# A change to a kernel

A Trainium2 kernel in raw Bass. Each change is traced through the code before it is run; then its result is given, and at the end why.

## The inputs

From the reference program:

~~~python
kernel_name = 'mk_conv_preact_d2_conv_nchw256_49dd4a'
_drawn_inputs = setup_inputs
def setup_inputs(seed: int = 0):
    np.random.seed(seed)
    _w = jnp.asarray
    def _rec_inputs():
        import jax
        import jax.numpy as jnp
        _gk = jax.random.key(seed)
        x = -0.0002023 + 1 * jax.random.normal(jax.random.fold_in(_gk, 1), (8, 256, 56, 56), jnp.float32)
        return x
    x = _rec_inputs()
    def _L0_conv_setup():
        import jax, jax.numpy as jnp
        import numpy as np
        KH, KW = (3, 3)
        PAD = 1
        STRIDE = 1
        IN_CH, OUT_CH = (256, 256)
        SPARSITY = 0.9
        key = jax.random.key(seed)
        kx, kw, km = jax.random.split(key, 3)
        x = jax.random.normal(kx, (8, IN_CH, 56, 56), dtype=jnp.float32)
        in_feats = IN_CH * KH * KW
        w_dense = jax.random.normal(kw, (OUT_CH, in_feats), dtype=jnp.float32) * 0.05
        mask = (jax.random.uniform(km, (OUT_CH, in_feats)) > SPARSITY).astype(jnp.float32)
        weight = w_dense * mask
        return {'x': x, 'weight': weight}
    _L0_conv_all = _L0_conv_setup()
    _L0_conv_in = {k: v for k, v in _L0_conv_all.items() if k in ('weight', )}
    del _L0_conv_all
    def _L1_conv_setup():
        import jax, jax.numpy as jnp
        from jax import lax
        import numpy as np
        WS = 4
        DIM = 8
        HEADS = 32
        TOT = 256
        CIN = 256
        COUT = 256
        NS = 1
        BN_EPS = 1e-05
        def _avg_pool5(x):
            s = lax.reduce_window(x, 0.0, lax.add, (1, 1, 5, 5), (1, 1, 1, 1), [(0, 0), (0, 0), (2, 2), (2, 2)])
            return s / 25.0
        key = jax.random.key(seed)
        k0, k1, k2 = jax.random.split(key, 3)
        B, H, W = (4, 192, 192)
        x = jax.random.normal(k0, (B, CIN, H, W), jnp.float32)
        qkv_w = jax.random.normal(k1, (3 * TOT, CIN), jnp.float32) * 0.02
        proj_w = jax.random.normal(k2, (COUT, TOT * (1 + NS)), jnp.float32) * 0.02
        bn_gamma = jnp.ones((COUT,), jnp.float32)
        bn_beta = jnp.zeros((COUT,), jnp.float32)
        bn_mean = jnp.zeros((COUT,), jnp.float32)
        bn_var = jnp.ones((COUT,), jnp.float32)
        return {'x': x, 'qkv_w': qkv_w, 'proj_w': proj_w, 'bn_gamma': bn_gamma, 'bn_beta': bn_beta, 'bn_mean': bn_mean, 'bn_var': bn_var}
    _L1_conv_all = _L1_conv_setup()
    _L1_conv_in = {k: v for k, v in _L1_conv_all.items() if k in ('qkv_w', 'proj_w', 'bn_gamma', 'bn_beta', 'bn_mean', 'bn_var', )}
    del _L1_conv_all
    return {
        "x": x,
        "L0_conv_weight": _L0_conv_in["weight"],
        "L1_conv_qkv_w": _L1_conv_in["qkv_w"],
        "L1_conv_proj_w": _L1_conv_in["proj_w"],
        "L1_conv_bn_gamma": _L1_conv_in["bn_gamma"],
        "L1_conv_bn_beta": _L1_conv_in["bn_beta"],
        "L1_conv_bn_mean": _L1_conv_in["bn_mean"],
        "L1_conv_bn_var": _L1_conv_in["bn_var"],
    }
def setup_inputs(seed=0):
    import zlib
    import numpy as np
    out = dict(_drawn_inputs(seed))
    spreads = {'L1_conv_bn_gamma': (1.0, 0.6),
     'L1_conv_bn_beta': (0.0, 0.1),
     'L1_conv_bn_mean': (0.0, 0.1),
     'L1_conv_bn_var': (1.0, 0.6)}
    factors = {}
    for name, (base, spread) in spreads.items():
        noise = np.random.default_rng([zlib.crc32(name.encode()), seed]).standard_normal(out[name].shape)
        drawn = base * np.exp(spread * noise) if base else spread * noise
        out[name] = jnp.asarray(drawn.astype(out[name].dtype))
    for name, factor in factors.items():
        out[name] = (out[name] * factor).astype(out[name].dtype)
    return out
~~~

## The kernel

This version passes the check below. Parts that the changes do not touch are left out, as marked.

~~~python
import numpy as np
import concourse.bass as bass
from concourse import mybir
from contextlib import ExitStack
F32 = mybir.dt.float32
F32R = mybir.dt.float32r
ALU = mybir.AluOpType
ACT = mybir.ActivationFunctionType
AXIS = mybir.AxisListType
B, C, H, W = 8, 256, 56, 56
P = 128
KT = C // P
MT = C // P
HW = H * W
TAPS = 3
PADW = W + 2
PRODUCTS = (1, 2, 0, 3)
FIRST_PRODUCTS = (0, 3, 1, 2)
TAP_SCALE = (1.0, 0.5, 0.5, 1.0)
PARTS = ((0, 0), (0, 1), (1, 0))
PAIRS = W // 2
CONV_H = 14
CONV_CHUNKS = H // CONV_H
CONV_IN = CONV_H + 2
CONV_N = CONV_H * PAIRS
CONV_D = KT * CONV_IN * PAIRS
CONV_STEPS = CONV_CHUNKS * len(PRODUCTS)
ALL_STEPS = B * CONV_STEPS
XP_STEPS = 2 * CONV_CHUNKS - 1
TAPS_K = KT * TAPS * C
WS = 4
TOK = WS * WS
WIN_PER_ROW = W // WS
ROWS = H // WS
ROW_TOK = WIN_PER_ROW * TOK
NWIN = 8
TT = NWIN * TOK
WINDOWS = ROWS * WIN_PER_ROW
TILES = -(-WINDOWS // NWIN)
CHUNKS = 7
CHUNK = HW // CHUNKS
FIRST_PARTS = ((0, 4), (4, CHUNKS))
DIM = 8
G = 2 * C // P
QUADS = P // 32
HEADS_Q = 32 // DIM
PLACES = 4
QW = HEADS_Q * (DIM + 1)
HEADS_B = G * HEADS_Q
SLOTS = NWIN + 1
GN_GROUP = C // 32
GN_EPS = 1e-5
BN_EPS = 1e-5
DEN_EPS = 1e-15
POOL_SCALE = 1.0 / 25.0
HEAD_ROWS = ROWS - 2
HEAD = HEAD_ROWS * ROW_TOK
DMA = 16
SET_UP = 5
WARM_GROUP_NORM, WARM_FIRST_TILE, WARM_TILE, WARM_START = 4, 16, 12, 22
CONSTS = 10
BANK_Q = 0
BANK_KV = 1
BANK_O = 2
BANK_A = 4
BANK_G = 2
BANK_IDLE = 3
BANK_C = ((4, 5), (6, 7))
def conv_bank(v, mt):
    c, kk = v // len(PRODUCTS) % CONV_CHUNKS, v % len(PRODUCTS)
    if v < CONV_STEPS:
        return BANK_C[kk % 2][mt]
    if (c, kk) == (0, len(PRODUCTS) - 1):
        return (BANK_O, BANK_Q)[mt]
    if (c, kk) == (1, 0):
        return (BANK_KV, BANK_C[0][1])[mt]
    return BANK_C[kk % 2][mt]
def product_of(v):
    return (FIRST_PRODUCTS if v < len(PRODUCTS) else PRODUCTS)[v % len(PRODUCTS)]
def tile_units(t):
    return 2 if (t + 1) * NWIN <= WINDOWS else 1
def parts_of_tile(t):
    first, end = t * NWIN, min((t + 1) * NWIN, WINDOWS)
    while first < end:
        row, col = divmod(first, WIN_PER_ROW)
        n = min(end - first, WIN_PER_ROW - col)
        yield row, col, n, first - t * NWIN
        first += n
STATS_AT = {(1 + (i + 1) // 4, (i + 1) % 4): i for i in range(CHUNKS)}
PAIRS_Q = -(-TILES // 2)
LOOPED = TILES - 5
FIRST_LOOPED = 1
SLOT_LEAD, SLOT_FIRST, SLOT_LOOP, SLOT_OUT = 160, 68, 80, (68, 44)
def gn0_of(img):
    return 2 * img - 1 if img else 0
def gn1_of(img):
    return 2 * img + 2 if img < B - 1 else 2 * img + 1
def build(nc, x, w_conv, w_q, w_kv, w_proj, bn, gavg, pool_m, ident, hmask, vinit, out):
    ctx = ExitStack()
    with ctx:
        def sb(name, shape, dtype=F32):
            return ctx.enter_context(nc.sbuf_tensor(name, shape, dtype))
        def sem(name):
            return ctx.enter_context(nc.semaphore(name))
# ... lines 105 to 118 left out
        qmaskp = sb("qmaskp", [P, 2])
        xs = sb("xs", [P, 2, KT, HW])
        xp = sb("xp", [P, KT, CONV_IN, PADW])
        dp = sb("dp", [P, 2, 2, CONV_D], F32R)
        st0 = sb("st0", [P, KT, CHUNKS, 6])
        st1 = sb("st1", [P, KT, 2 * CONV_CHUNKS, 6])
        mv = sb("mv", [P, KT, 2])
        dev = sb("dev", [P, 8, KT])
# ... lines 127 to 138 left out
        qs = sb("qs", [P, G, 2, 2 * TT])
        kv_part = sb("kv_part", [TT, 2, 2 * C], F32R)
        kr = sb("kr", [TT, 2, 2 * C])
        ve = sb("ve", [TT, 2, PLACES, 2, C // DIM * (DIM + 1)])
# ... lines 143 to 148 left out
        ps = ctx.enter_context(nc.psum_tensor("ps", [P, 8, 512], F32))
# ... lines 150 to 152 left out
        wq_raw = at[:].rearrange("p q e n -> p (q e n)")[:, 0:KT * C].rearrange("p (k o) -> p k o", k=KT)
        wspace = xs[:, 1].rearrange("p k n -> p (k n)")
        wraw = wspace[:, 0:TAPS * TAPS_K].rearrange("p (a x o) -> p a x o", x=TAPS, o=C)
        wsum = wspace[:, TAPS * TAPS_K:(TAPS + 1) * TAPS_K].rearrange("p (a o) -> p a o", o=C)
        wouter = qs[:].rearrange("p m e n -> p (m e n)")[:, 0:TAPS_K].rearrange("p (a o) -> p a o", o=C)
        wprod = (wraw[:, :, 0, :], wsum, wraw[:, :, 1, :], wraw[:, :, 2, :])
        x_first_loaded = [[sem(f"x_first_loaded{kt}{i}") for i in range(len(FIRST_PARTS))] for kt in range(KT)]
        x_loaded = sem("x_loaded")
        x_tail_loaded = sem("x_tail_loaded")
# ... lines 162 to 176 left out
        kv_high = sem("kv_high")
        v_ready = sem("v_ready")
        vp_raw = sem("vp_raw")
        q_ready = sem("q_ready")
        qraw_ready = sem("qraw_ready")
        qp_ready = sem("qp_ready")
        at_ready = sem("at_ready")
        y_ready = sem("y_ready")
        w_high = sem("w_high")
        att_w_high = sem("att_w_high")
        xh_high = sem("xh_high")
        d_high = sem("d_high")
        root_ready = sem("root_ready")
        set_up = sem("set_up")
        conv_added = sem("conv_added")
        w_step = sem("w_step")
        w_ready = sem("w_ready")
        xp_ready = sem("xp_ready")
        d_ready = sem("d_ready")
        d_low = sem("d_low")
        gn_in = sem("gn_in")
        gn_step = sem("gn_step")
        gn_var = sem("gn_var")
        st0_done = sem("st0_done")
        st1_done = sem("st1_done")
        bn_ready = sem("bn_ready")
        bn_step = sem("bn_step")
        xh_ready = sem("xh_ready")
        xh_low = sem("xh_low")
        kv_low = sem("kv_low")
        att_w_low = sem("att_w_low")
        masked = sem("masked")
        den_ready = sem("den_ready")
        rcp_ready = sem("rcp_ready")
        ao_ready = sem("ao_ready")
        q_step = sem("q_step")
        qsum_ready = sem("qsum_ready")
        vp_ready = sem("vp_ready")
        out_ready = sem("out_ready")
        block = ctx.enter_context(nc.Block())
        def xs_row(img, mt, row):
            return xs[:, img % 2, mt, row * ROW_TOK:(row + 1) * ROW_TOK]
        def held(eng, value):
            return value if isinstance(value, int) else eng.to_reg(value)
        @block.sync
        def _(sp):
            def load_x(img, part):
                lo, hi, loaded = ((0, HEAD, x_loaded), (HEAD, HW, x_tail_loaded))[part]
                for kt in range(KT):
                    sp.dma_start(xs[:, img % 2, kt, lo:hi], x[img, kt * P:(kt + 1) * P, lo:hi]).then_inc(loaded, DMA)
            def store_row(b, row):
                t = ((row + 1) * WIN_PER_ROW - 1) // NWIN
                sp.wait_ge(out_ready, b * TILES + t + 1)
                for mt in range(MT):
                    sp.dma_start(out[b, mt * P:(mt + 1) * P, row * ROW_TOK:(row + 1) * ROW_TOK],
                                 xs_row(b, mt, row)).then_inc(stored, DMA)
            sp.dma_start(bnp[:], bn).then_inc(bn_loaded, DMA)
            for kt in range(KT):
                for i, (lo, hi) in enumerate(FIRST_PARTS):
                    sp.dma_start(xs[:, 0, kt, lo * CHUNK:hi * CHUNK],
                                 x[0, kt * P:(kt + 1) * P, lo * CHUNK:hi * CHUNK]).then_inc(x_first_loaded[kt][i], DMA)
            sp.dma_start(wraw[:, 0:TAPS], w_conv[:, 0:1]).then_inc(w_loaded, DMA)
# ... lines 239 to 245 left out
            sp.wait_ge(c_loaded, CONSTS * DMA)
            sp.wait_ge(w_ready, len(PRODUCTS))
            load_x(1, 0)
            load_x(1, 1)
            for b in range(B):
                for row in range(ROWS):
                    store_row(b, row)
                    if b + 2 < B and row in (HEAD_ROWS - 1, ROWS - 1):
                        sp.wait_ge(stored, (b * ROWS + row + 1) * (MT * DMA))
                        load_x(b + 2, int(row == ROWS - 1))
            sp.wait_ge(stored, B * MT * ROWS * DMA)
        @block.tensor
        def _(pe):
            def keep_warm(n, bank=BANK_IDLE):
                for _ in range(n):
                    nc.tensor.matmul(ps[:, bank, :], wkv[:, 0, 0, 0:P], wkv[:, 0, 0, :], start=True, stop=True)
            def at_slot(offset):
                pe.addr_align(bass.FETCH_BLOCK_INSTRUCTIONS, offset=offset, max_nops=0)
            def product(v, mt):
                kk = v % len(PRODUCTS)
                k = product_of(v)
                if v < len(PRODUCTS):
                    pe.wait_ge(w_ready, kk + 1)
                pe.wait_ge(d_low, v + 1)
                pe.wait_ge(conv_added, 2 * v + mt + 1)
                n = 0
                for part_w, part_d in PARTS:
                    for kt in range(KT):
                        for dy in range(TAPS):
                            d0 = (kt * CONV_IN + dy) * PAIRS
                            last = nc.tensor.matmul(
                                ps[:, conv_bank(v, mt), 0:CONV_N],
                                wc[:, part_w, k, kt * TAPS + dy, mt * P:(mt + 1) * P],
                                dp[:, kk % 2, part_d, d0:d0 + CONV_N],
                                start=(n == 0), stop=(n == len(PARTS) * KT * TAPS - 1))
                            n += 1
                last.then_inc(conv_done, 1)
            def group_sum(n, s):
                pe.wait_ge(gn_in, 2 * n + s + 1)
                src = mv[:, :, 0] if s == 0 else dev[:, 1, :]
                nc.tensor.matmul(ps[:, BANK_G, s * KT:(s + 1) * KT], gav[:], src,
                                 start=True, stop=True).then_inc(gsum_done, 1)
            def keys_values(n, e):
                pe.wait_ge(xh_low, n)
                for i, (part_w, part_x) in enumerate(PARTS):
                    for kt in range(KT):
                        last = nc.tensor.matmul(ps[0:TT, BANK_KV, :], xt[:, part_x, kt, e, :], wkv[:, part_w, kt, :],
                                                start=(i == 0 and kt == 0), stop=(i == len(PARTS) - 1 and kt == KT - 1))
                last.then_inc(kv_done, 1)
            def q_of_pair(tokens=2 * TT):
                for mt in range(MT):
                    for i, (part_w, part_x) in enumerate(PARTS):
                        for kt in range(KT):
                            last = nc.tensor.matmul(
                                ps[:, BANK_Q, mt * 2 * TT:mt * 2 * TT + tokens],
                                wq[:, part_w, kt, mt * P:(mt + 1) * P],
                                xt[:, part_x, kt, :, :].rearrange("p e t -> p (e t)")[:, 0:tokens],
                                start=(i == 0 and kt == 0), stop=(i == len(PARTS) - 1 and kt == KT - 1))
                last.then_inc(q_done, 1)
            def pooled(n):
                pe.wait_ge(kv_low, n)
                for part in range(2):
                    last = nc.tensor.matmul(ps[0:TT, BANK_KV, :], poolm[:], kv_part[:, part, :],
                                            start=(part == 0), stop=(part == 1))
                last.then_inc(pool_done, 1)
            def keys_times_values(h, e, units):
                for gg in range(2):
                    for r in range(units):
                        for q in range(QUADS):
                            k0 = h * C + gg * P + 32 * q
                            v0 = (gg * QUADS + q) * QW
                            last = nc.tensor.matmul(
                                ps[32 * q:32 * q + 32, BANK_A + 2 * h + r, gg * PLACES * QW:(gg + 1) * PLACES * QW],
                                kr[64 * r:64 * r + 64, e, k0:k0 + 32],
                                ve[64 * r:64 * r + 64, e, :, h, v0:v0 + QW], start=True, stop=True)
                last.then_inc(ktv_done, 1)
            def attend(e, units):
                for u in range(units):
                    for g in range(G):
                        for r in range(2):
                            for c in range(4):
                                w = 4 * u + c
                                k0 = ((g % 2) * PLACES + c) * QW
                                last = nc.tensor.matmul(
                                    ps[32 * c:32 * c + 32, BANK_O + r, (u * G + g) * QW:(u * G + g + 1) * QW],
                                    qs[64 * r:64 * r + 64, g, e, w * 32:w * 32 + 32],
                                    kvm[64 * r:64 * r + 64, g // 2, u, k0:k0 + QW],
                                    start=True, stop=True)
                last.then_inc(att_done, 1)
            def project(e, units, mts=range(MT)):
                n = units * TT // 2
                for mt in mts:
                    for q in range(QUADS):
                        last = nc.tensor.matmul(ps[:, BANK_Q, mt * TT:mt * TT + n],
                                                wp[:, q, mt * P:(mt + 1) * P], at[:, q, e, 0:n],
                                                start=(q == 0), stop=(q == QUADS - 1))
                if mt == MT - 1:
                    last.then_inc(proj_done, 1)
            def turn(units):
                for r in range(2):
                    for u in range(units):
                        last = nc.tensor.transpose(ps[:, BANK_O + r, u * P:(u + 1) * P],
                                                   ao[:, (2 * r + u) * P:(2 * r + u + 1) * P], idn[:])
                    last.then_inc(tr_done, 1)
            def tile(T, pair, e, s=None, v=None):
                def is_tile(d):
                    return s is None or 0 <= s + d < TILES
                def units(d):
                    return 2 if s is None else tile_units(s + d)
                n0, n1, n2, n3, n4 = [held(pe, T + d) for d in range(5)]
                masks, pairs = held(pe, T * 2 + 2), held(pe, pair + 1)
                half = None if v is None else {0: (v - 1, 1), TILES - 3: (v, 0), TILES - 2: (v, 1),
                                               TILES - 1: (v + 1, 0)}.get(s)
                if is_tile(2):
                    pe.wait_ge(xh_low, n3)
                    pe.wait_ge(vp_raw, n2)
                    keys_values(n3, e)
                if s == 0 and v is not None:
                    pe.wait_ge(conv_added, 2 * v + 3)
                pe.wait_ge(w_loaded, DMA)
                pe.wait_ge(masked, masks)
# ... lines 367 to 371 left out
                if is_tile(1):
                    pe.wait_ge(w_loaded, DMA)
                    pe.wait_ge(v_ready, n2)
                    keys_times_values(0, 1 - e, units(1))
                    pe.wait_ge(w_loaded, DMA)
                    pe.wait_ge(vp_ready, n2)
                    keys_times_values(1, 1 - e, units(1))
                if half and s == 0:
                    pe.wait_ge(qraw_ready, pairs - 1)
                    product(*half)
                if e == 0:
                    if is_tile(2) and s != 0:
                        if is_tile(3):
                            pe.wait_ge(xh_low, n4)
                        pe.wait_ge(y_ready, n0)
                        q_of_pair(2 * TT if is_tile(3) else TT // 2)
                elif is_tile(-1):
# ... lines 389 to 391 left out
                    project(1 - e, 2, (0,) if is_tile(2) else range(MT))
                if half and s == TILES - 1:
                    product(*half)
                pe.wait_ge(ao_ready, n1)
                turn(units(0))
                if half and s == TILES - 2:
                    pe.wait_ge(masked, masks)
                    product(*half)
                if is_tile(2):
                    pooled(n3)
                if e == 1 and is_tile(-1) and is_tile(2):
                    project(1 - e, 2, (1,))
                if s == 0:
                    if half:
                        pe.wait_ge(conv_added, 2 * v + 4)
                    pe.wait_ge(xh_low, n4)
                    pe.wait_ge(qraw_ready, pairs - 1)
# ... lines 409 to 418 left out
            def first_keys_times_values(b):
                pe.wait_ge(w_loaded, DMA)
                pe.wait_ge(v_ready, b * TILES + 1)
                keys_times_values(0, 0, 2)
                pe.wait_ge(w_loaded, DMA)
                pe.wait_ge(vp_ready, b * TILES + 1)
                keys_times_values(1, 0, 2)
            def attention(b):
# ... lines 427 to 439 left out
                for s in range(FIRST_LOOPED + LOOPED, TILES):
                    if s - FIRST_LOOPED - LOOPED < len(SLOT_OUT):
                        at_slot(SLOT_OUT[s - FIRST_LOOPED - LOOPED])
                    tile(t0 + s, p0 + s // 2, s % 2, s, v)
            def last_tile(b):
                pe.wait_ge(at_ready, (b + 1) * TILES)
                pe.wait_ge(y_ready, (b + 1) * TILES)
                project(0, 1)
            def first_tile(b):
                pe.wait_ge(xh_low, b * TILES + 1)
                keys_values(b * TILES + 1, 0)
            def second_tile(b):
                pe.wait_ge(xh_low, b * TILES + 2)
                pe.wait_ge(y_ready, b * TILES + 1)
                q_of_pair()
                pe.wait_ge(vp_raw, b * TILES + 1)
                keys_values(b * TILES + 2, 1)
            def later_chunks(b):
                for c in range(1, CONV_CHUNKS):
                    for kk in range(len(PRODUCTS)):
                        v = b * CONV_STEPS + c * len(PRODUCTS) + kk
                        if b >= 1 and (c, kk) == (1, 0):
                            continue
                        if b >= 1 and (c, kk) == (1, 1):
                            product(v, 1)
                            last_tile(b - 1)
                            continue
                        product(v, 0)
                        if b + 1 < B and (c, kk) == (CONV_CHUNKS - 1, 1):
                            group_sum(gn0_of(b + 1), 1)
                        product(v, 1)
                        if b + 1 < B and (c, kk) == (CONV_CHUNKS - 1, 0):
                            group_sum(gn0_of(b + 1), 0)
            def first_chunk(b):
# ... lines 474 to 487 left out
                pooled(b * TILES + 2)
                pe.wait_ge(conv_added, 2 * (v + 3) + 4)
                first_keys_times_values(b)
            pe.wait_ge(gav_loaded, DMA)
            for s in range(2):
                group_sum(0, s)
            for _ in range(WARM_START):
                nc.tensor.matmul(ps[:, BANK_IDLE, 0:P], gav[:], gav[:], start=True, stop=True)
            for v in range(len(PRODUCTS)):
                for mt in range(MT):
                    product(v, mt)
# ... lines 499 to 515 left out
                    pooled(b * TILES + 2)
                attention(b)
            last_tile(B - 1)
        @block.scalar
        def _(act):
            def root(n):
                act.wait_ge(gn_var, n + 1)
                nc.scalar.activation(dev[:, 3, :], dev[:, 2, :], ACT.Sqrt).then_inc(root_ready, 1)
            def taps_high(k, first=0, end=KT):
                a = slice(first * TAPS, end * TAPS)
                nc.scalar.activation(wc[:, 0, k, a], wprod[k][:, a], ACT.Copy,
                                     scale=TAP_SCALE[k]).then_inc(w_high, 1)
            def split(v):
                act.wait_ge(d_ready, v + 1)
                if v >= 2:
                    act.wait_ge(conv_done, 2 * v - 2)
                nc.scalar.copy(dp[:, v % 2, 0, :], dt[:, v % 2, :]).then_inc(d_high, 1)
            def split_tile(b, t):
                act.wait_ge(xh_ready, b * TILES + t + 1)
                if t >= 2:
                    act.wait_ge(kv_done, b * TILES + t - 1)
                    act.wait_ge(q_done, b * PAIRS_Q + t // 2)
                nc.scalar.copy(xt[:, 0, :, t % 2, :], xh[:, t % 2]).then_inc(xh_high, 1)
            def keys_values(b, t):
                act.wait_ge(kv_done, b * TILES + t + 1)
                if t >= 1:
                    act.wait_ge(pool_done, b * TILES + t)
                nc.scalar.copy(kv_part[:, 0, :], ps[0:TT, BANK_KV, :])
                if t >= 2:
                    act.wait_ge(ktv_done, 2 * (b * TILES + t) - 3)
                nc.scalar.activation(kr[:, t % 2, 0:C], ps[0:TT, BANK_KV, 0:C], ACT.Relu)
                for e in range(PLACES):
                    last = nc.scalar.activation(
                        ve[:, t % 2, e, 0].rearrange("p (n m) -> p n m", m=DIM + 1)[:, :, 0:DIM],
                        ps[0:TT, BANK_KV, C:2 * C].rearrange("p (n m) -> p n m", m=DIM),
                        ACT.Copy, scale=vmask[:, e:e + 1])
                last.then_inc(v_ready, 1)
            def pooled_keys_values(b, t):
                act.wait_ge(pool_done, b * TILES + t + 1)
                nc.scalar.activation(kr[:, t % 2, C:2 * C], ps[0:TT, BANK_KV, 0:C], ACT.Relu, scale=POOL_SCALE)
                if b or t:
                    act.wait_ge(vp_ready, b * TILES + t)
                nc.scalar.activation(vpraw[:], ps[0:TT, BANK_KV, C:2 * C], ACT.Copy, scale=POOL_SCALE).then_inc(vp_raw, 1)
            def q_of_pair(b, i):
                n = 2 * TT if 2 * i + 1 < TILES else TT // 2
                act.wait_ge(q_done, b * PAIRS_Q + i + 1)
                if i >= 1:
                    act.wait_ge(qsum_ready, b * PAIRS_Q + i)
                nc.scalar.copy(qraw[:].rearrange("p (m n) -> p m n", m=MT)[:, :, 0:n],
                               ps[:, BANK_Q, :].rearrange("p (m n) -> p m n", m=MT)[:, :, 0:n]).then_inc(qraw_ready, 1)
            def q_of_tile(b, t):
                act.wait_ge(qraw_ready, b * PAIRS_Q + t // 2 + 1)
                if t >= 2:
                    act.wait_ge(att_done, b * TILES + t - 1)
                n = tile_units(t) * TT // 2
                for a in range(2):
                    last = nc.scalar.activation(
                        qs[:, 0:MT, t % 2, 0:2 * n].rearrange("p m (w a t) -> p m w a t", a=2, t=TOK)[:, :, :, a, :],
                        qraw[:].rearrange("p (m e n) -> p m e n", m=MT, e=2)[:, :, t % 2, 0:n].rearrange(
                            "p m (w t) -> p m w t", t=TOK),
                        ACT.Relu, scale=qmask[:, a:a + 1])
                last.then_inc(q_ready, 1)
            def pooled_q(b, t):
                act.wait_ge(qsum_ready, b * PAIRS_Q + t // 2 + 1)
                if t >= 2:
                    act.wait_ge(att_done, b * TILES + t - 1)
                n = tile_units(t) * TT // 2
                for a in range(2):
                    last = nc.scalar.activation(
                        qs[:, MT:G, t % 2, 0:2 * n].rearrange("p m (w a t) -> p m w a t", a=2, t=TOK)[:, :, :, a, :],
                        qsum[:].rearrange("p (m e n) -> p m e n", m=MT, e=2)[:, :, t % 2, 0:n].rearrange(
                            "p m (w t) -> p m w t", t=TOK),
                        ACT.Relu, scale=qmaskp[:, a:a + 1])
                last.then_inc(qp_ready, 1)
            def batch_norm(b, t):
                n = tile_units(t) * TT // 2
                act.wait_ge(proj_done, b * TILES + t + 1)
                if t >= 2 or b and t == 0:
                    act.wait_ge(out_ready, b * TILES + t - min(t, 1))
                for mt in range(MT):
                    last = nc.scalar.activation(yb[:, t % 2, mt, 0:n], ps[:, BANK_Q, mt * TT:mt * TT + n],
                                                ACT.Identity, bias=bns[:, mt:mt + 1], scale=bni[:, mt:mt + 1])
                last.then_inc(y_ready, 1)
            def turned(b, t):
                n = tile_units(t)
                for r in range(2):
                    act.wait_ge(tr_done, 2 * (b * TILES + t) + r + 1)
                    last = nc.scalar.copy(
                        at[:, 2 * r:2 * r + 2, t % 2, 0:n * 64].rearrange("p a (w t) -> p w a t", t=TOK),
                        ps[:, BANK_O + r, 0:n * P].rearrange("p (w a t) -> p w a t", a=2, t=TOK))
                last.then_inc(at_ready, 1)
            def attention(b):
                for s in range(-1, TILES):
                    if s == 1 and b + 1 < B:
                        split((b + 1) * CONV_STEPS + len(PRODUCTS) + 1)
                    if s % 2 == 0 and s + 1 < TILES:
                        pooled_q(b, s + 1)
                    if s % 2:
                        if 0 <= s and s + 2 < TILES:
                            q_of_tile(b, s + 2)
                        if s >= 0:
# ... lines 617 to 622 left out
                    else:
                        if 0 < s and s + 2 < TILES:
                            q_of_pair(b, s // 2 + 1)
                        if s >= 0:
# ... lines 627 to 639 left out
            def later_chunks(b):
                for c in range(1, CONV_CHUNKS):
                    for kk in range(len(PRODUCTS)):
                        v = b * CONV_STEPS + c * len(PRODUCTS) + kk
                        if b + 1 < B and (c, kk) == (CONV_CHUNKS - 1, 1):
                            root(gn0_of(b + 1))
                        if v + 2 < ALL_STEPS:
                            split(v + 2)
                        if b >= 1 and (c, kk) == (1, 0):
                            batch_norm(b - 1, TILES - 1)
# ... lines 650 to 683 left out
            nc.scalar.copy(wkv[:, 0], wkv_raw)
            nc.scalar.copy(wq[:, 0], wq_raw).then_inc(att_w_high, 1)
            nc.scalar.copy(poolm[:], poolm_raw).then_inc(y_ready, 1)
            act.wait_ge(bn_step, 9)
            for v in range(2, len(PRODUCTS)):
# ... lines 689 to 708 left out
        def _(dve):
            def step(n, k, ins):
                ins.then_inc(gn_step, 1)
                dve.wait_ge(gn_step, 8 * n + k)
            def channel_stats(n, stats):
                for kt in range(KT):
                    last = nc.vector.bn_aggr(mv[:, kt, :], stats[:, kt, :, :].rearrange("p c s -> p (c s)"))
                last.then_inc(gn_in, 1)
            def group_means(n, dst):
                dve.wait_ge(gn_in, 2 * n + 1)
                dve.wait_ge(gsum_done, 2 * n + 1)
                step(n, 1, nc.vector.tensor_copy(dst[:, 0, :], ps[:, BANK_G, 0:KT]))
                step(n, 2, nc.vector.tensor_tensor(dev[:, 0, :], mv[:, :, 0], dst[:, 0, :], ALU.subtract))
                step(n, 3, nc.vector.tensor_tensor(dev[:, 7, :], dev[:, 0, :], dev[:, 0, :], ALU.mult))
                nc.vector.tensor_tensor(dev[:, 1, :], dev[:, 7, :], mv[:, :, 1], ALU.add).then_inc(gn_in, 1)
            def group_variances(n):
                dve.wait_ge(gsum_done, 2 * n + 2)
                nc.vector.tensor_scalar(dev[:, 2, :], ps[:, BANK_G, KT:2 * KT], GN_EPS, None,
                                        ALU.add).then_inc(gn_var, 1)
            def group_norm_end(n, dst):
                dve.wait_ge(gn_var, n + 1)
                dve.wait_ge(root_ready, n + 1)
                step(n, 4, nc.vector.reciprocal(dev[:, 4, :], dev[:, 3, :]))
                step(n, 5, nc.vector.tensor_tensor(dev[:, 5, :], dev[:, 4, :], dev[:, 2, :], ALU.mult))
                step(n, 6, nc.vector.tensor_tensor(dev[:, 6, :], dev[:, 5, :], dev[:, 3, :], ALU.add))
                step(n, 7, nc.vector.tensor_scalar(dev[:, 7, :], dev[:, 6, :], 0.5, None, ALU.mult))
                step(n, 8, nc.vector.reciprocal(dst[:, 1, :], dev[:, 7, :]))
            def stats_x(img, i):
                for kt in range(KT):
                    last = nc.vector.bn_stats(st0[:, kt, i, :], xs[:, img % 2, kt, i * CHUNK:(i + 1) * CHUNK])
                last.then_inc(st0_done, 1)
            def fill_xp(img, row, rows, to):
                for kt in range(KT):
                    last = nc.vector.tensor_scalar(
                        xp[:, kt, to:to + rows, 1:W + 1],
                        xs[:, img % 2, kt, row * W:(row + rows) * W].rearrange("p (y x) -> p y x", x=W),
                        gn0[:, 0, kt:kt + 1], gn0[:, 1, kt:kt + 1], ALU.subtract, ALU.mult)
                return last
            def xp_of_chunk(img, c):
                if img or c:
                    dve.wait_ge(d_ready, img * CONV_STEPS + c * len(PRODUCTS))
                if c == 0:
                    for col in (0, PADW - 1):
                        nc.vector.memset(xp[:, :, 1:CONV_IN, col], 0.0)
                    nc.vector.memset(xp[:, :, 0, :], 0.0)
                    fill_xp(img, 0, CONV_IN - 1, 1).then_inc(xp_ready, 1)
                else:
                    edge = int(c == CONV_CHUNKS - 1)
                    nc.vector.tensor_copy(xp[:, :, 0:2, :], xp[:, :, CONV_H:CONV_IN, :]).then_inc(xp_ready, 1)
                    dve.wait_ge(xp_ready, img * XP_STEPS + c * 2)
                    if edge:
                        nc.vector.memset(xp[:, :, CONV_IN - 1, :], 0.0)
                    fill_xp(img, c * CONV_H + 1, CONV_H - edge, 2).then_inc(xp_ready, 1)
            def product_inputs(v):
                if v >= ALL_STEPS:
                    return
                (img, c), kk = divmod(v // len(PRODUCTS), CONV_CHUNKS), v % len(PRODUCTS)
                if kk == 0:
                    xp_of_chunk(img, c)
                    dve.wait_ge(xp_ready, img * XP_STEPS + c * 2 + 1)
                if v >= 2:
                    dve.wait_ge(d_low, v - 1)
                d = [xp[:, :, :, j:j + W - 1:2].rearrange("p k y x -> p (k y) x") for j in range(4)]
                in0, in1, op = ((d[0], d[2], ALU.subtract), (d[1], d[2], ALU.add),
                                (d[2], d[1], ALU.subtract), (d[1], d[3], ALU.subtract))[product_of(v)]
                nc.vector.tensor_tensor(dt[:, v % 2, :].rearrange("p (y x) -> p y x", x=PAIRS),
                                        in0, in1, op).then_inc(d_ready, 1)
            def low_parts(v):
                if v >= ALL_STEPS:
                    return
                dve.wait_ge(d_high, v + 1)
                nc.vector.tensor_tensor(dp[:, v % 2, 1, :], dt[:, v % 2, :], dp[:, v % 2, 0, :].bitcast(F32),
                                        ALU.subtract).then_inc(d_low, 1)
            def add_product(v, mt):
                (img, c), kk = divmod(v // len(PRODUCTS), CONV_CHUNKS), v % len(PRODUCTS)
                k = product_of(v)
                dve.wait_ge(conv_done, 2 * v + mt + 1)
                if kk:
                    dve.wait_ge(conv_added, 2 * v + mt + 3)
                pair = xs[:, img % 2, mt, c * (CONV_H * W):(c + 1) * (CONV_H * W)].rearrange("p (n e) -> p n e", e=2)
                for e, op in {0: ((0, ALU.add),), 1: ((0, ALU.add), (1, ALU.add)),
                              2: ((0, ALU.add), (1, ALU.subtract)), 3: ((1, ALU.subtract),)}[k]:
                    last = nc.vector.tensor_tensor(pair[:, :, e], pair[:, :, e],
                                                   ps[:, conv_bank(v, mt), 0:CONV_N], op)
                last.then_inc(conv_added, 1)
                if kk == len(PRODUCTS) - 1:
                    dve.wait_ge(conv_added, 2 * v + mt + 5)
                    for half in range(2):
                        o = c * (CONV_H * W) + half * CONV_N
                        last = nc.vector.bn_stats(st1[:, mt, 2 * c + half, :], xs[:, img % 2, mt, o:o + CONV_N])
                    last.then_inc(st1_done, 1)
            def later_chunks(b):
                for c in range(1, CONV_CHUNKS):
                    for kk in range(len(PRODUCTS)):
                        v = b * CONV_STEPS + c * len(PRODUCTS) + kk
                        at = (c, kk) if b + 1 < B else None
                        if b == 0 or (c, kk) != (1, 0):
                            low_parts(v + 1)
                        if at == (CONV_CHUNKS - 1, 1):
                            group_means(gn0_of(b + 1), gn0)
                        if at == (CONV_CHUNKS - 1, 2):
                            group_norm_end(gn0_of(b + 1), gn0)
                        product_inputs(v + 2)
                        if at == (CONV_CHUNKS - 1, 0):
                            dve.wait_ge(st0_done, (b + 2) * CHUNKS)
                            channel_stats(gn0_of(b + 1), st0)
                        add_product(v, 0)
                        if at == (CONV_CHUNKS - 1, 1):
                            group_variances(gn0_of(b + 1))
                        add_product(v, 1)
                        if at in STATS_AT:
                            if STATS_AT[at] == 0:
                                dve.wait_ge(x_loaded, (b + 1) * (KT * DMA))
                            if STATS_AT[at] == CHUNKS - 1:
                                dve.wait_ge(x_tail_loaded, (b + 1) * (KT * DMA))
                            stats_x(b + 1, STATS_AT[at])
            def first_chunk(b):
                v = (b + 1) * CONV_STEPS
                n = gn1_of(b)
                dve.wait_ge(st1_done, (b + 1) * (CONV_CHUNKS * MT))
                channel_stats(n, st1)
                low_parts(v + 1)
                group_means(n, gn1)
                product_inputs(v + 2)
                add_product(v, 0)
                group_variances(n)
                add_product(v, 1)
                group_norm_end(n, gn1)
                normalize_tile(b, 0)
                low_parts(v + 2)
                tile_low(b, 0)
                normalize_tile(b, 1)
                product_inputs(v + 3)
                tile_low(b, 1)
                add_product(v + 1, 0)
                add_product(v + 1, 1)
                low_parts(v + 3)
                kv_low_part(b, 0)
                product_inputs(v + 4)
                add_product(v + 2, 0)
                normalize_tile(b, 2)
                add_product(v + 2, 1)
                low_parts(v + 4)
                tile_low(b, 2)
                kv_low_part(b, 1)
                product_inputs(v + 5)
                add_product(v + 3, 0)
                mask(b, 0, 0)
                mask(b, 0, 1)
            def normalize_tile(b, t):
                if t >= 2:
                    dve.wait_ge(xh_high, b * TILES + t - 1)
                for row, col, n, first in parts_of_tile(t):
                    for kt in range(KT):
                        last = nc.vector.tensor_scalar(
                            xh[:, t % 2, kt, first * TOK:(first + n) * TOK].rearrange("p (w r c) -> p w r c", r=WS, c=WS),
                            xs_row(b, kt, row).rearrange("p (r w c) -> p w r c", r=WS, c=WS)[:, col:col + n],
                            gn1[:, 0, kt:kt + 1], gn1[:, 1, kt:kt + 1], ALU.subtract, ALU.mult)
                last.then_inc(xh_ready, 1)
            def tile_low(b, t):
                dve.wait_ge(xh_high, b * TILES + t + 1)
                nc.vector.tensor_tensor(xt[:, 1, :, t % 2, :], xh[:, t % 2], xt[:, 0, :, t % 2, :].bitcast(F32),
                                        ALU.subtract).then_inc(xh_low, 1)
            def kv_low_part(b, t):
                dve.wait_ge(v_ready, b * TILES + t + 1)
                nc.vector.tensor_tensor(kv_part[:, 1, :], ps[0:TT, BANK_KV, :], kv_part[:, 0, :].bitcast(F32),
                                        ALU.subtract).then_inc(kv_low, 1)
            def weights(b, t):
                n = tile_units(t) * HEADS_B
                o = ps[0:TT, BANK_O:BANK_O + 2, 0:n * (DIM + 1)].rearrange("p r (h m) -> p r h m", m=DIM + 1)
                dve.wait_ge(att_done, b * TILES + t + 1)
                nc.vector.tensor_scalar(den[:, :, 0:n], o[:, :, :, DIM], DEN_EPS, None, ALU.add).then_inc(den_ready, 1)
                dve.wait_ge(den_ready, b * TILES + t + 1)
                nc.vector.reciprocal(rcp[:, :, 0:n], den[:, :, 0:n]).then_inc(rcp_ready, 1)
            def outputs(b, t):
                n = tile_units(t) * HEADS_B
                o = ps[0:TT, BANK_O:BANK_O + 2, 0:n * (DIM + 1)].rearrange("p r (h m) -> p r h m", m=DIM + 1)
                dve.wait_ge(rcp_ready, b * TILES + t + 1)
                if t >= 1:
                    dve.wait_ge(tr_done, 2 * (b * TILES + t))
                nc.vector.tensor_tensor(
                    ao[:].rearrange("p (r h m) -> p r h m", r=2, m=DIM)[:, :, 0:n, :], o[:, :, :, 0:DIM],
                    rcp[:, :, 0:n].unsqueeze(3).to_broadcast([TT, 2, n, DIM]),
                    ALU.mult).then_inc(ao_ready, 1)
            def mask(b, t, h):
                n = tile_units(t)
                dve.wait_ge(ktv_done, 2 * (b * TILES + t) + h + 1)
                nc.vector.tensor_tensor(
                    kvm[:, h, 0:n].rearrange("p r (g c) -> p r g c", g=2),
                    ps[:, BANK_A + 2 * h:BANK_A + 2 * h + n, 0:2 * PLACES * QW].rearrange("p r (g c) -> p r g c", g=2),
                    hm4[:].unsqueeze(1).unsqueeze(1).to_broadcast([P, n, 2, PLACES * QW]),
                    ALU.mult).then_inc(masked, 1)
            def attention(b):
                normalize_tile(b, 3)
                tile_low(b, 3)
                v = (b + 1) * CONV_STEPS + len(PRODUCTS)
                for s in range(TILES):
                    weights(b, s)
                    outputs(b, s)
                    if s == 2 and b + 1 < B:
                        low_parts(v + 1)
                    if s + 2 < TILES:
                        kv_low_part(b, s + 2)
                    if s + 1 < TILES:
                        mask(b, s + 1, 0)
                        mask(b, s + 1, 1)
                    if s == 0 and b + 1 < B:
                        add_product(v - 1, 1)
                    if s + 4 < TILES:
# ... lines 918 to 944 left out
            for k in range(4):
                nc.vector.memset(dev[:, k, :], 0.0).then_inc(conv_added, 1)
            def w_do(n, ins):
                ins.then_inc(w_step, 1)
                dve.wait_ge(w_step, n)
            def taps_low(k, first=0, end=KT):
                a = slice(first * TAPS, end * TAPS)
                dve.wait_ge(w_high, {0: 2 * end - 1, 3: 4, 1: 5, 2: 6}[k])
                last = nc.vector.scalar_tensor_tensor(wc[:, 1, k, a], wprod[k][:, a], TAP_SCALE[k],
                                                      wc[:, 0, k, a].bitcast(F32), ALU.mult, ALU.subtract)
                if end == KT:
                    last.then_inc(w_ready, 1)
            for kt in range(KT):
                for i, (lo, hi) in enumerate(FIRST_PARTS):
                    dve.wait_ge(x_first_loaded[kt][i], DMA)
                    for n in range(lo, hi):
                        last = nc.vector.bn_stats(st0[:, kt, n, :], xs[:, 0, kt, n * CHUNK:(n + 1) * CHUNK])
            last.then_inc(st0_done, CHUNKS)
            dve.wait_ge(st0_done, CHUNKS)
            dve.wait_ge(conv_added, 4)
            channel_stats(0, st0)
            taps_low(0, 0, 1)
            group_means(0, gn0)
            group_variances(0)
            group_norm_end(0, gn0)
            product_inputs(0)
            taps_low(0, 1)
            low_parts(0)
            product_inputs(1)
            taps_low(3)
            low_parts(1)
# ... lines 976 to 1014 left out
            for b in range(B):
# ... lines 1016 to 1018 left out
                else:
                    dve.wait_ge(st1_done, B * (CONV_CHUNKS * MT))
                    channel_stats(gn1_of(b), st1)
                    group_means(gn1_of(b), gn1)
# ... lines 1023 to 1065 left out
            def spread_pooled(b, t):
                pool.wait_ge(vp_raw, b * TILES + t + 1)
                if b == 0 and t == 0:
                    pool.wait_ge(set_up, SET_UP)
                nc.gpsimd.tensor_tensor(
                    ve[:, t % 2, :, 1].rearrange("p e (n m) -> p e n m", m=DIM + 1)[:, :, :, 0:DIM],
                    vpraw[:].rearrange("p (n m) -> p n m", m=DIM).unsqueeze(1).to_broadcast([TT, PLACES, C // DIM, DIM]),
                    vmask[:].unsqueeze(2).unsqueeze(3).to_broadcast([TT, PLACES, C // DIM, DIM]),
                    ALU.mult).then_inc(vp_ready, 1)
            def add_tile(b, t):
                pool.wait_ge(y_ready, b * TILES + t + 2)
                for row, col, n, first in parts_of_tile(t):
                    for mt in range(MT):
                        xrow = xs_row(b, mt, row).rearrange("p (r w c) -> p w r c", r=WS, c=WS)[:, col:col + n]
                        last = nc.gpsimd.tensor_tensor(
                            xrow, yb[:, t % 2, mt, first * TOK:(first + n) * TOK].rearrange("p (w r c) -> p w r c", r=WS, c=WS),
                            xrow, ALU.add)
                last.then_inc(out_ready, 1)
# ... lines 1084 to 1096 left out
def kernel(x, L0_conv_weight, L1_conv_qkv_w, L1_conv_proj_w, L1_conv_bn_gamma, L1_conv_bn_beta,
# ... lines 1098 to 1100 left out
    def channels_first(w, split):
        return np.ascontiguousarray(w.reshape((split, P) + w.shape[1:]).swapaxes(0, 1))
# ... lines 1103 to 1124 left out
    args = [nc.dram_tensor(n, a.shape, F32, kind="ExternalInput").ap() for n, a in arrays.items()]
    out = nc.dram_tensor("out", (B, C, H, W), F32, kind="ExternalOutput").ap()
# ... lines 1127 to 1130 left out
~~~

## The check

Each version is built for the chip and then run in the instruction-level simulator with its race detector on. The run must end, and the outputs must be finite and agree with the reference within bounds. A version can fail by a data race, a semaphore race, a deadlock, NaN or inf, wrong values, a read of memory that it has not written, or a refusal by the build. The simulator fills memory that was never written with NaN and refuses most reads of bytes that still belong to an earlier tile.

## Change 1, to the kernel above

~~~diff
--- before.py
+++ after.py
@@ -203,6 +203,7 @@
         bn_step = sem("bn_step")
         xh_ready = sem("xh_ready")
         xh_low = sem("xh_low")
+        kv_part_high = sem("kv_part_high")
         kv_low = sem("kv_low")
         att_w_low = sem("att_w_low")
         masked = sem("masked")
@@ -303,6 +304,7 @@
                                 start=(i == 0 and kt == 0), stop=(i == len(PARTS) - 1 and kt == KT - 1))
                 last.then_inc(q_done, 1)
             def pooled(n):
+                pe.wait_ge(v_ready, n)
                 pe.wait_ge(kv_low, n)
                 for part in range(2):
                     last = nc.tensor.matmul(ps[0:TT, BANK_KV, :], poolm[:], kv_part[:, part, :],
@@ -540,7 +542,7 @@
                 act.wait_ge(kv_done, b * TILES + t + 1)
                 if t >= 1:
                     act.wait_ge(pool_done, b * TILES + t)
-                nc.scalar.copy(kv_part[:, 0, :], ps[0:TT, BANK_KV, :])
+                nc.scalar.copy(kv_part[:, 0, :], ps[0:TT, BANK_KV, :]).then_inc(kv_part_high, 1)
                 if t >= 2:
                     act.wait_ge(ktv_done, 2 * (b * TILES + t) - 3)
                 nc.scalar.activation(kr[:, t % 2, 0:C], ps[0:TT, BANK_KV, 0:C], ACT.Relu)
@@ -791,12 +793,15 @@
                     last = nc.vector.tensor_tensor(pair[:, :, e], pair[:, :, e],
                                                    ps[:, conv_bank(v, mt), 0:CONV_N], op)
                 last.then_inc(conv_added, 1)
-                if kk == len(PRODUCTS) - 1:
-                    dve.wait_ge(conv_added, 2 * v + mt + 5)
-                    for half in range(2):
-                        o = c * (CONV_H * W) + half * CONV_N
-                        last = nc.vector.bn_stats(st1[:, mt, 2 * c + half, :], xs[:, img % 2, mt, o:o + CONV_N])
-                    last.then_inc(st1_done, 1)
+                if kk == len(PRODUCTS) - 1 and not (c == 0 and mt == 0 and img):
+                    row_stats(v, mt)
+            def row_stats(v, mt):
+                img, c = divmod(v // len(PRODUCTS), CONV_CHUNKS)
+                dve.wait_ge(conv_added, 2 * v + mt + 5)
+                for half in range(2):
+                    o = c * (CONV_H * W) + half * CONV_N
+                    last = nc.vector.bn_stats(st1[:, mt, 2 * c + half, :], xs[:, img % 2, mt, o:o + CONV_N])
+                last.then_inc(st1_done, 1)
             def later_chunks(b):
                 for c in range(1, CONV_CHUNKS):
                     for kk in range(len(PRODUCTS)):
@@ -851,10 +856,11 @@
                 low_parts(v + 4)
                 tile_low(b, 2)
                 kv_low_part(b, 1)
-                product_inputs(v + 5)
                 add_product(v + 3, 0)
                 mask(b, 0, 0)
                 mask(b, 0, 1)
+                row_stats(v + 3, 0)
+                product_inputs(v + 5)
             def normalize_tile(b, t):
                 if t >= 2:
                     dve.wait_ge(xh_high, b * TILES + t - 1)
@@ -870,7 +876,7 @@
                 nc.vector.tensor_tensor(xt[:, 1, :, t % 2, :], xh[:, t % 2], xt[:, 0, :, t % 2, :].bitcast(F32),
                                         ALU.subtract).then_inc(xh_low, 1)
             def kv_low_part(b, t):
-                dve.wait_ge(v_ready, b * TILES + t + 1)
+                dve.wait_ge(kv_part_high, b * TILES + t + 1)
                 nc.vector.tensor_tensor(kv_part[:, 1, :], ps[0:TT, BANK_KV, :], kv_part[:, 0, :].bitcast(F32),
                                         ALU.subtract).then_inc(kv_low, 1)
             def weights(b, t):
~~~

### Trace

1. The hunks in order.
- A new semaphore, `kv_part_high`.
- PE `pooled(n)` gains `pe.wait_ge(v_ready, n)` ahead of `kv_low`.
- ACT `keys_values`: the copy from `BANK_KV` into `kv_part[:, 0, :]` now increments `kv_part_high`.
- `add_product`: its statistics tail becomes `row_stats`, skipped for c == 0, mt == 0, img > 0.
- `first_chunk`: `product_inputs(v + 5)` moves behind the two masks, and `row_stats(v + 3, 0)` is called just before it.
- `kv_low_part` waits for `kv_part_high` instead of `v_ready`.

2. Is each deferred statistic still taken exactly once? For b = 0, v = 16, so v + 3 = 19. Then `divmod(4, 4)` gives img 1, c 0, and kk is 3, so mt 0 is skipped inline and `row_stats(19, 0)` takes it. For b = 6, v = 112 and v + 3 = 115, which is img 7, c 0: the same. The mt 1 half runs in `attention` as `add_product(v - 1, 1)` with v = 20, which is step 19, and passes the condition. Image 0 stays inline. Later chunks have c > 0. Every image still makes eight `st1_done` increments, so `(b + 1) * (CONV_CHUNKS * MT)` is met.

3. Does `row_stats(19, 0)` wait for the right value? `conv_added` starts with four increments from the `dev` memsets. Before `add_product(19, 0)` the count is 4 + 38 = 42, and after it 43. The wait is 2·19 + 0 + 5 = 43, so it covers exactly that write to `xs`. Only DVE increments this semaphore, in program order. `st1[:, 0, 0:2]` is rewritten after `channel_stats(n, st1)` at the head of `first_chunk`, now even later than before. Chunk 0 of image 1, kt 0, has no other writer here: its products are finished and its `add_tile` belongs to the next attention. This closes.

4. Could moving `product_inputs(21)` behind the masks close a cycle? The masks need `ktv_done`. On PE, `first_keys_times_values` follows a wait `2 * (v + 3) + 4` = 42, met before `add_product(19, 0)`, then waits for `v_ready` and `vp_ready` of tile 0. On ACT, the consumer of step 21 is `split((b + 1) * CONV_STEPS + len(PRODUCTS) + 1)`, which is step 21, in `attention` at s == 1. DVE's `low_parts(21)` is at s == 2. Neither precedes the masks in the printed order. Some of ACT's and PE's first-chunk lines are left out, so the whole interleaving cannot be written down, but no printed wait needs `d_ready` = 22 before the masks.

5. Are the operands of `product_inputs(21)` safe? It has kk = 1, so it does not refill `xp`. It overwrites `dt[:, 1]` after `d_low` ≥ 20, which means `low_parts(19)` has finished; that one had waited for `d_high` 20, ACT's copy out of the same slot. This closes.

6. Does the new PE wait deadlock? `pooled(n)` asks for `v_ready` n, where before `kv_low` n already implied it. ACT reaches `v_ready` for tile t after `ktv_done` ≥ 2(bT + t) − 3, the same wait that it had. The old chain was stricter, so nothing new has to come first.

7. Is the overwrite of `BANK_KV` still ordered? `pooled` writes it with `start=True`. The `v_ready` wait covers ACT's Relu and its four masked copies, and `kv_low` covers DVE's read and `kv_part[:, 1]`. `kv_part[:, 0]` is written before `kv_part_high`, hence before `kv_low`. The next tile's copy waits for `pool_done`, so `kv_part` is not overwritten early. Ordered.

8. Does the new semaphore count correctly? There is one increment per ACT `keys_values(b, t)`, so tile index bT + t gives bT + t + 1, the value waited for. ACT alone increments it, attached to the engine instruction. DVE's read of `kv_part[:, 0]` therefore sees landed data.

9. What runs between `kv_part_high` and `v_ready`? On ACT: the Relu reading `ps[0:TT, BANK_KV, 0:C]`, then four activations reading `ps[0:TT, BANK_KV, C:2 * C]`. On DVE, now released: `nc.vector.tensor_tensor(kv_part[:, 1, :], ps[0:TT, BANK_KV, :], ...)`. TT = 8·16 = 128, so both cover all four quadrants of bank 1, and DVE reads all 512 columns. Previously `v_ready`, attached to the last of those five activations, put DVE's read after all of them.

10. Does any remaining wait separate them? Take tile 0 of b = 0: ACT's copy raises `kv_part_high` to 1, and ACT proceeds straight to the Relu, as the `ktv_done` wait exists only for t ≥ 2. DVE may be standing at `kv_low_part(b, 0)` with `dve.wait_ge(kv_part_high, 1)` and start then. No ACT wait between that copy and the five reads involves this tile's `kv_low`. For a middle tile, t = 5, ACT's `ktv_done` wait orders against PE, not against DVE's read. The last tile has the same shape. So ACT's five reads and DVE's read of one bank are unordered.

11. Do two reads matter? By bytes alone, two reads conflict on nothing, and neither alters the values. The Trainium skill's PSUM page, however, says that any two different engines on one bank × quadrant at the same time collide, ScalarE read with VectorE read included, with wrong data for colliding readers. Both instructions stream hundreds of elements per partition, so overlap is likely whenever DVE is already waiting. The remaining uncertainty is whether the detector counts a read against a read.

12. Weighing. The statistics, the moved product inputs, the counts and the overwrite of `BANK_KV` all close. What does not close is DVE's early read of bank 1 beside ACT's Relu and four masked copies: the removed `v_ready` wait was the only order, and the new wait in `pooled` protects only the later write. The forecast is a PSUM bank conflict; passing remains possible if two reads are not flagged.

Verdict before the run: it fails with a data race (chance of passing: 36 in 100).

### Result

The version failed with a data race.

~~~text
PsumBankConflict: PSUM bank conflict (core 0): DVE READ(ps) and the earlier Activation READ(ps) both use PSUM bank 1, partitions 0-31, and nothing orders them: the earlier instruction is Activation instruction #41 and engine DVE is only synchronized with Activation instructions through #36.
Prior Instruction I-13583 : ACT Activation out=[dt.float32@ve_set+1728:[[4608, 128], [9, 32], [1, 8]]] in=[dt.float32@ps_set+768:[[4096, 128], [1, 256]], 0, dt.float32@vmask_set+3:[[4, 128], [1, 1]], 0] func=ActivationFunctionType.Copy  update:S[v_ready]++1
Current Instruction I-21184 : DVE TensorTensor wait:S[kv_part_high]>=1 out=[dt.float32r@kv_part_set+512:[[1024, 128], [1, 512]]] in=[dt.float32@ps_set+512:[[4096, 128], [1, 512]], dt.float32@kv_part_set:[[1024, 128], [1, 512]]] op=AluOpType.subtract  update:S[kv_low]++1
~~~

## Trying a fix

Steps 9 to 11 found it: the DVE READ with `S[kv_part_high]>=1` meets Activation's last masked copy, I-13583, #41, in bank 1, while DVE knows Activation only through #36. A repair must put `kv_low_part` behind `v_ready`; holding ACT for `kv_low` instead rests on left-out ordering.

~~~diff
--- before.py
+++ after.py
@@ -878,4 +878,5 @@
             def kv_low_part(b, t):
                 dve.wait_ge(kv_part_high, b * TILES + t + 1)
+                dve.wait_ge(v_ready, b * TILES + t + 1)
                 nc.vector.tensor_tensor(kv_part[:, 1, :], ps[0:TT, BANK_KV, :], kv_part[:, 0, :].bitcast(F32),
                                         ALU.subtract).then_inc(kv_low, 1)
~~~

The `v_ready` increment sits on the last of ACT's reads, so all five precede DVE's read of bank 1, as in the passing version. The early start of the low part is given up; the statistics and product inputs stay deferred. No cycle is new in this wait. A fault in those moves, hidden because the first conflict stopped the run, is the remaining risk; their printed counts close, so passing is likely. Chance of passing: 88 in 100.

The patched version passed the check.

The pass confirms that `v_ready` cures the conflict; the deferred `row_stats` and `product_inputs(v + 5)` ran with it, but neither was tested alone, and the patched version was not run on a chip. "A repair must" is too strong: holding ACT's reads for `kv_low` would also order the pair, its deadlock risk resting on left-out lines. The early low part is given up, leaving the `kv_part_high` wait and `pooled`'s new wait redundant.

## Why change 1 failed

The Trainium skill's PSUM page decides it: two engines on one bank × quadrant at the same time collide, reads against reads included, whatever the columns. Before the change, `kv_low_part` waited for `v_ready`, raised by the last of ACT's reads. A chip would be harmed if the reads overlap in time: the page measured `PSUM_COLLISION` and mostly wrong data for colliding reads. This kernel on a chip was not run.

The trace in hindsight. The forecast was right, by the true cause. Step 10 decided it, and step 11 found the rule for two reads. The result settles step 11's "remaining uncertainty": the checker does count a read against a read.

Step 7 overstates. "The next tile's copy waits for `pool_done`" holds only for t ≥ 1; the code has `if t >= 1:`, so tile 0 of a later image has no such wait there. Its `kv_done` wait follows PE's matmul order instead, through partly left-out lines. Steps 4 and 10 rest partly on left-out ACT and PE lines. The patched version keeps the deferred `row_stats` and the moved `product_inputs(v + 5)`.

To carry over. When a wait is moved to an earlier increment of the same producer, list every PSUM access that the producer makes after that increment. If any shares a bank and quadrant with the consumer's access, and no other wait orders the two, they can collide even when both only read.
